# A change to a kernel

A Trainium2 kernel in Tile for eight cores. Each change is traced through the code before it is run; then its result is given, and at the end why.

## The inputs

From the reference program:

~~~python
kernel_name = 'mk_prb_d1_jaxref_r8_732617'
~~~

The reference program's inputs, by name, type and shape, before any split over the cores:

~~~text
L0_attn_x: bfloat16 [4, 1024, 256]
L0_attn_w_qkv: bfloat16 [6144, 256]
L0_attn_w_out: bfloat16 [256, 2048]
L0_ffn_up_kernel: bfloat16 [256, 1024]
L0_ffn_up_bias: bfloat16 [1024]
L0_ffn_down_kernel: bfloat16 [1024, 256]
L0_ffn_down_bias: bfloat16 [256]
~~~

## The kernel

This version passes the check below.

~~~python
import math
import numpy as np
import concourse.bass as bass
import concourse.tile as tile
from concourse import mybir
from concourse.replica_groups import get_cc_xor_peer_info
BF = mybir.dt.bfloat16
F16 = mybir.dt.float16
F32 = mybir.dt.float32
I32 = mybir.dt.int32
U16 = mybir.dt.uint16
ACT = mybir.ActivationFunctionType
ALU = mybir.AluOpType
AX = mybir.AxisListType
S = 1024
D = 256
HD = 128
NH = 8
SCALE = 1.0 / math.sqrt(HD)
SHIFT = 16.0
ORDER = [(h, q) for h in range(5) for q in range(2)] + [(h, q) for q in range(2) for h in range(5, 8)]
def input_shard_spec():
    b = ("core_a", "core_b")
    return {
        "L0_attn_x": (b, None, None),
        "L0_attn_w_out": (None, "hbm"),
        "L0_ffn_up_kernel": (None, "hbm"),
        "L0_ffn_up_bias": ("hbm",),
        "L0_ffn_down_kernel": ("hbm", None),
    }
def _tables():
    inv = 1.0 / 10000.0 ** (np.arange(0, HD, 2, dtype=np.float64) / HD)
    pos = np.arange(S).reshape(128, 8).T.reshape(-1)
    f = np.outer(inv, pos.astype(np.float64))
    cos = np.concatenate([np.cos(f), np.cos(f)], 0)
    sin = np.concatenate([np.sin(f), -np.sin(f)], 0)
    return [a.astype(np.float16) for a in (np.eye(128), cos, sin)]
def kernel(tc, ins, outs):
    nc = tc.nc
    out = outs[0]
    x, wqkv, wout = ins["L0_attn_x"], ins["L0_attn_w_qkv"], ins["L0_attn_w_out"]
    upk, upb = ins["L0_ffn_up_kernel"], ins["L0_ffn_up_bias"]
    dnk, dnb = ins["L0_ffn_down_kernel"], ins["L0_ffn_down_bias"]
    eyeh_d, cos_d, sin_d = [
        nc.inline_tensor(a, name=n) for a, n in zip(_tables(), ("eyeh_c", "cos_c", "sin_c"))
    ]
    from contextlib import ExitStack
    with ExitStack() as st:
        cst = st.enter_context(tc.sbuf_pool(name="cst", bufs=1))
        shr = st.enter_context(tc.sbuf_pool(name="shr", bufs=1))
        work = st.enter_context(tc.sbuf_pool(name="work", bufs=2))
        pps = st.enter_context(tc.sbuf_pool(name="pp", bufs=2))
        ps_s = st.enter_context(tc.psum_pool(name="ps_s", bufs=2))
        ps_o = st.enter_context(tc.psum_pool(name="ps_o", bufs=1))
        ps_m = st.enter_context(tc.psum_pool(name="ps_m", bufs=2))
        V, A, P, G = nc.vector, nc.scalar, nc.tensor, nc.gpsimd
        A.preload_act_table_set("natural_log_exp_and_others")
        x_sb = cst.tile([128, 8, D], BF, name="x_sb")
        xr = x[0].rearrange("(p t) d -> p t d", p=128)
        eyeh = cst.tile([128, 128], F16, name="eyeh")
        cos = cst.tile([128, S], F16, name="cos")
        sin = cst.tile([128, S], F16, name="sin")
        wT = cst.tile([128, 2, 24 * 128], BF, name="wT")
        woT = cst.tile([128, NH, D], BF, name="woT")
        nc.sync.dma_start(out=x_sb[:, 0:4], in_=xr[:, 0:4])
        nc.sync.dma_start(out=x_sb[:, 4:8], in_=xr[:, 4:8])
        nc.scalar.dma_start(out=eyeh[:], in_=eyeh_d[:])
        nc.scalar.dma_start(out=sin[:], in_=sin_d[:])
        nc.scalar.dma_start(out=cos[:], in_=cos_d[:])
        pid = nc.sync.partition_id()
        half = pid % 2
        def load_w(g, a, b):
            nc.sync.dma_start_transpose(
                out=wT[:, :, (g * 8 + a) * 128 : (g * 8 + b) * 128],
                in_=wqkv[bass.ds(half * 1024 + g * 2048 + a * 128, (b - a) * 128), :],
            )
        load_w(1, 0, 1)
        load_w(0, 0, 1)
        load_w(2, 0, 4)
        load_w(1, 1, 4)
        load_w(0, 1, 4)
        load_w(2, 4, 8)
        load_w(1, 4, 8)
        load_w(0, 4, 8)
        nc.sync.dma_start_transpose(out=woT[:], in_=wout[:, :])
        ff = cst.tile([128, 2048], BF, name="ff")
        nc.sync.dma_start(
            out=ff[:, 0:1024].rearrange("p (t n) -> p t n", t=2),
            in_=upk[:, :].rearrange("(t p) n -> p t n", p=128),
        )
        nc.sync.dma_start(
            out=ff[:, 1024:2048].rearrange("p (t n) -> p t n", t=4),
            in_=dnk[:, :].rearrange("(t p) n -> p t n", p=128),
        )
        ub_b = cst.tile([128, 4], BF, name="ub_b")
        with nc.allow_non_contiguous_dma("bias"):
            nc.sync.dma_start(out=ub_b[:], in_=upb[:].rearrange("(t p) -> p t", p=128))
        db_b = cst.tile([128, D], BF, name="db_b")
        nc.sync.dma_start(out=db_b[:], in_=dnb[:].partition_broadcast(128))
        ub = cst.tile([128, 4], F32, name="ub")
        db_h = cst.tile([128, D], F32, name="db_h")
        shift = cst.tile([128, 1], F32, name="shift")
        nc.gpsimd.memset(shift[:], -SHIFT)
        eps = cst.tile([128, 1], F32, name="eps")
        nc.gpsimd.memset(eps[:], 1e-5)
        st.enter_context(
            tc.manual_schedule(
                engines={
                    mybir.EngineType.PE,
                    mybir.EngineType.Activation,
                    mybir.EngineType.DVE,
                    mybir.EngineType.Pool,
                }
            )
        )
        st6 = cst.tile([128, 8, 6], F32, name="st6")
        mv = cst.tile([128, 8, 2], F32, name="mv")
        lnv = cst.tile([128, 8], F32, name="lnv")
        rstd = cst.tile([128, 8], F32, name="rstd")
        xn = cst.tile([128, 8, D], F16, name="xn")
        xnT = cst.tile([128, 2, S], F16, name="xnT")
        v_sb = cst.tile([128, 8, NH, 130], F16, name="v_sb")
        G.memset(v_sb[:, :, :, 128:129], 1.0)
        qk = cst.tile([128, 2 * NH, S], F16, name="qk")
        oT = cst.tile([128, NH, S], F16, name="oT")
        rcp = cst.tile([128, NH, 8], F32, name="rcp")
        hT = cst.tile([128, 4, S], BF, name="hT")
        yres = cst.tile([128, 8, D], F32, name="yres")
        ysend = cst.tile([128, 8, D], BF, name="ysend")
        fq = cst.tile([128, 2048], BF, name="fq")
        def ln_stats(t0, n):
            for t in range(t0, t0 + n):
                V.bn_stats(st6[:, t], x_sb[:, t])
        def ln_aggr(t0):
            for t in range(t0, t0 + 4):
                V.bn_aggr(mv[:, t], st6[:, t])
            ln_rstd(t0)
        def ln_rstd(t0):
            sl = slice(t0, t0 + 4)
            A.activation(lnv[:, sl], mv[:, sl, 1], ACT.Ln, bias=eps[:])
            A.activation(rstd[:, sl], lnv[:, sl], ACT.Exp, scale=-0.5)
        def ln_apply(t0):
            for t in range(t0, t0 + 4):
                V.tensor_scalar(
                    xn[:, t], x_sb[:, t], mv[:, t, 0:1], rstd[:, t : t + 1], ALU.subtract, ALU.mult
                )
        def xn_transpose(t0):
            pt = ps_m.tile([128, 2, 4, 128], F16, name="pt", tag="m")
            for t in range(4):
                for d in range(2):
                    P.transpose(pt[:, d, t], xn[:, t0 + t, d * 128 : (d + 1) * 128], eyeh[:])
            src = pt[:].rearrange("p d t c -> p d (t c)")
            dst = xnT[:, :, t0 * 128 : t0 * 128 + 512]
            A.activation(dst[:, 0], src[:, 0], ACT.Copy)
            V.tensor_copy(dst[:, 1], src[:, 1])
        def residual(t):
            V.scalar_tensor_tensor(yres[:, t], x_sb[:, t], 0.5, db_h[:], ALU.mult, ALU.add)
        def v_proj(g, t):
            pv = ps_m.tile([128, 512], F32, name="pv", tag="m")
            for d in range(2):
                P.matmul(
                    pv[:],
                    lhsT=xnT[:, d, t * 128 : (t + 1) * 128],
                    rhs=wT[:, d, 2048 + g * 512 : 2560 + g * 512],
                    start=d == 0,
                    stop=d == 1,
                )
            dst = v_sb[:, t, g * 4 : g * 4 + 4, 0:128]
            src = pv[:].rearrange("p (h e) -> p h e", h=4)
            if t % 2:
                V.tensor_copy(dst, src)
            else:
                A.activation(dst, src, ACT.Copy)
        raws = {}
        def qk_proj(o, n):
            if o not in raws:
                raws[o] = work.tile([128, S], F16, name="raw", tag="raw")
            pq = ps_m.tile([128, 512], F32, name="pq", tag="m")
            for d in range(2):
                P.matmul(
                    pq[:],
                    lhsT=wT[:, d, o * 128 : (o + 1) * 128],
                    rhs=xnT[:, d, n * 512 : (n + 1) * 512],
                    start=d == 0,
                    stop=d == 1,
                )
            A.activation(raws[o][:, n * 512 : (n + 1) * 512], pq[:], ACT.Copy)
        def rope(o, sl, ce, ae):
            raw = raws[o]
            w = sl.stop - sl.start
            rot = work.tile([128, S], F16, name="rot", tag="rot")
            cs = work.tile([128, S], F16, name="cs", tag="cs")
            V.tensor_tensor(rot[0:64, :w], raw[64:128, sl], sin[64:128, sl], ALU.mult)
            V.tensor_tensor(rot[64:128, :w], raw[0:64, sl], sin[0:64, sl], ALU.mult)
            ce.tensor_tensor(cs[:, :w], raw[:, sl], cos[:, sl], ALU.mult)
            ae.tensor_tensor(qk[:, o, sl], cs[:, :w], rot[:, :w], ALU.add)
        s_of, p_of, o_of = {}, {}, {}
        def unit(i):
            return ORDER[i // 4] + (i % 4,)
        def scores(i):
            scores_mm(i)
            scores_exp(i)
        def scores_mm(i):
            h, qb, p = unit(i)
            if p == 0:
                p_of[h, qb] = pps.tile([128, 8, 512], BF, name="pT", tag="pT")
            s = s_of[i] = ps_s.tile([128, 2, 512], F32, name="s", tag="s")
            for j in range(2):
                kt = 2 * p + j
                P.matmul(
                    s[:, j],
                    lhsT=qk[:, NH + h, kt * 128 : (kt + 1) * 128],
                    rhs=qk[:, h, qb * 512 : (qb + 1) * 512],
                    start=True,
                    stop=True,
                )
        def scores_exp(i):
            h, qb, p = unit(i)
            A.activation(
                p_of[h, qb][:, 2 * p : 2 * p + 2],
                s_of.pop(i)[:],
                ACT.Exp,
                bias=shift[:],
                scale=SCALE,
            )
        def values(i, kts=None):
            h, qb, p = unit(i)
            if p == 0:
                o_of[h, qb] = [
                    ps_o.tile([128, 512], F32, name=f"po{k}", tag=f"po{k}") for k in range(2)
                ]
            for k in range(2):
                values_half(h, qb, k, kts or (2 * p, 2 * p + 1))
                if p == 3:
                    normalize(h, qb, k)
        def values_half(h, qb, k, kts):
            po, pT = o_of[h, qb][k], p_of[h, qb]
            for kt in kts:
                for q in range(2):
                    qt = 2 * k + q
                    P.matmul(
                        po[:, q * 129 : q * 129 + 129],
                        lhsT=pT[:, kt, qt * 128 : (qt + 1) * 128],
                        rhs=v_sb[:, kt, h, 0:129],
                        start=(kt == 0 and q == 0),
                        stop=(kt == 7),
                        skip_group_check=True,
                    )
        on_of = {}
        def normalize(h, qb, k):
            pov = o_of[h, qb][k][:, 0:258].rearrange("p (q e) -> p q e", e=129)
            r = rcp[:, h, qb * 4 + 2 * k : qb * 4 + 2 * k + 2]
            V.reciprocal(r, pov[:, :, 128])
            if k == 0:
                on_of[h, qb] = work.tile([128, 4, 128], F16, name="on", tag="on")
            V.tensor_tensor(
                on_of[h, qb][:, 2 * k : 2 * k + 2],
                pov[:, :, 0:128],
                r.unsqueeze(2).to_broadcast([128, 2, 128]),
                ALU.mult,
            )
        def o_transpose(h, qb, qts=range(4), eng=None):
            if ORDER.index((h, qb)) < 9:
                nc.sync.dma_start_transpose(
                    out=oT[:, h, qb * 512 : (qb + 1) * 512].rearrange("p (a b) -> p a b", a=4),
                    in_=on_of[h, qb][:].rearrange("p a b -> p (a b)"),
                )
                return
            pt = ps_m.tile([128, 4, 128], F16, name="pt", tag="m")
            for qt in qts:
                P.transpose(pt[:, qt], on_of[h, qb][:, qt], eyeh[:])
            a, b = qts[0], qts[-1] + 1
            dst = oT[:, h, qb * 512 + a * 128 : qb * 512 + b * 128]
            src = pt[:, a:b].rearrange("p a b -> p (a b)")
            if eng is A:
                A.activation(dst, src, ACT.Copy)
            else:
                V.tensor_copy(dst, src)
        def quantize_ops():
            T = shr.tile([128, 64, 32], BF, name="qT", offset=0)
            X = shr.tile([128, 64, 32], BF, name="qX", offset=4096)
            B = shr.tile([128, 64, 32], BF, name="qA", offset=8192)
            N = shr.tile([128, 64, 32], BF, name="qN", offset=12288)
            L = shr.tile([128, 64, 32], BF, name="qL", offset=16384)
            am = cst.tile([128, 64], F32, name="am")
            sc = cst.tile([128, 64], F32, name="sc")
            rs = cst.tile([128, 64], F32, name="rs")
            u = lambda ap: ap.bitcast(U16)
            ops = []
            for c in range(4):
                b = slice(16 * c, 16 * c + 16)
                f = slice(512 * c, 512 * c + 512)
                t, x_, a, n, l = T[:, b], X[:, b], B[:, b], N[:, b], L[:, b]
                am_, sc_, rs_ = am[:, b], sc[:, b], rs[:, b]
                bc = lambda ap: ap.unsqueeze(2).to_broadcast([128, 16, 32])
                ops += [
                    lambda t=t, f=f: V.transpose(t.rearrange("p a b -> p (a b)"), ff[:, f]),
                    lambda t=t, am_=am_: V.tensor_reduce(
                        am_, t, AX.X, ALU.max, apply_absolute_value=True
                    ),
                    lambda am_=am_: V.tensor_scalar(am_, am_, 1e-30, None, ALU.max),
                    lambda am_=am_, sc_=sc_: V.tensor_scalar(
                        sc_.bitcast(I32), am_.bitcast(I32), 0x7F800000, None, ALU.bitwise_and
                    ),
                    lambda sc_=sc_: V.tensor_scalar(sc_, sc_, 0.25, None, ALU.mult),
                    lambda sc_=sc_, rs_=rs_: V.reciprocal(rs_, sc_),
                    lambda x_=x_, t=t, rs_=rs_: V.tensor_tensor(x_, t, bc(rs_), ALU.mult),
                    lambda x_=x_, a=a: V.tensor_scalar(u(a), u(x_), 0x7FFF, None, ALU.bitwise_and),
                    lambda n=n, a=a: V.tensor_scalar(u(n), u(a), 32.0, None, ALU.add),
                    lambda n=n: V.tensor_scalar(u(n), u(n), 0x7FC0, None, ALU.bitwise_and),
                    lambda n=n: V.tensor_scalar(n, n, 1.0, 6.0, ALU.max, ALU.min),
                    lambda l=l, a=a: V.tensor_scalar(l, a, 0.25, 0.5, ALU.is_ge, ALU.mult),
                    lambda a=a: V.tensor_scalar(a, a, 0.75, 0.5, ALU.is_ge, ALU.mult),
                    lambda l=l, a=a: V.tensor_tensor(l, l, a, ALU.add),
                    lambda n=n, l=l: V.scalar_tensor_tensor(n, n, -1.0, l, ALU.add, ALU.add),
                    lambda x_=x_: V.tensor_scalar(u(x_), u(x_), 0x8000, None, ALU.bitwise_and),
                    lambda n=n, x_=x_: V.tensor_tensor(u(n), u(n), u(x_), ALU.bitwise_or),
                    lambda t=t, n=n, sc_=sc_: V.tensor_tensor(t, n, bc(sc_), ALU.mult),
                    lambda t=t, f=f: V.transpose(fq[:, f], t.rearrange("p a b -> p (a b)")),
                ]
            return ops
        upq = fq[:, 0:1024].rearrange("p (t n) -> p t n", t=2)
        dnq = fq[:, 1024:2048].rearrange("p (t n) -> p t n", t=4)
        def ffn_up(f, n):
            ph = ps_m.tile([128, 512], F32, name="ph", tag="m")
            for d in range(2):
                P.matmul(
                    ph[:],
                    lhsT=upq[:, d, f * 128 : (f + 1) * 128],
                    rhs=xnT[:, d, n * 512 : (n + 1) * 512],
                    start=d == 0,
                    stop=d == 1,
                )
            A.activation(
                hT[:, f, n * 512 : (n + 1) * 512], ph[:], ACT.Gelu_apprx_tanh, bias=ub[:, f : f + 1]
            )
        def project(t, heads, ffn, dst):
            py = ps_m.tile([128, D], F32, name="py", tag="m")
            ts_ = slice(t * 128, (t + 1) * 128)
            mm = [(hT[:, f, ts_], dnq[:, f]) for f in range(4 if ffn else 0)]
            mm += [(oT[:, h, ts_], woT[:, h]) for h in heads]
            for k, (a, b) in enumerate(mm):
                P.matmul(py[:], lhsT=a, rhs=b, start=k == 0, stop=k == len(mm) - 1)
            V.tensor_tensor(dst[:, t], py[:], yres[:, t], ALU.add)
        def project_last(c):
            ts = (4 + 2 * c, 5 + 2 * c)
            py = ps_s.tile([128, 2, 512], F32, name="s", tag="s")[:, 0]
            for j, t in enumerate(ts):
                P.matmul(
                    py[:, j * D : (j + 1) * D],
                    lhsT=oT[:, 7, t * 128 : (t + 1) * 128],
                    rhs=woT[:, 7],
                    start=True,
                    stop=True,
                )
            sl = slice(ts[0], ts[1] + 1)
            V.tensor_tensor(
                ysend[:, sl], py.rearrange("p (a b) -> p a b", a=2), yres[:, sl], ALU.add
            )
        spans = [(0, 4), (4, 6), (6, 8)]
        pair, gath, off = [], [], 0
        for c, (t0, t1) in enumerate(spans):
            n = (t1 - t0) * D
            pair.append(shr.tile([128, n], BF, name=f"pair{c}", offset=off))
            gath.append(shr.tile([128, 4, n], BF, name=f"gath{c}", offset=off + 2 * n))
            off += 10 * n
        osum = cst.tile([128, 8, D], BF, name="osum")
        outv = out[:].rearrange("b (p t) d -> p b t d", p=128)
        groups = [list(range(8))]
        def route(arm, r, to):
            me = arm.logical - arm.logical % 8 + r
            return get_cc_xor_peer_info(me, r ^ to, node_id_4=arm.node_id_4)
        def arrivals(arm, senders, to):
            return sum(bin(route(arm, k, to).peer_dma_mask).count("1") for k in senders)
        def send(cc, arm, c, to, dst, src, sem):
            via = route(arm, arm.logical % 8, to)
            cc.remote_dma(
                dst,
                src,
                remote_sem=sem,
                pid=via.peer_pid,
                routing_id=via.peer_routing_id,
                dma_engine_mask=via.peer_dma_mask,
            )
        def flat(t, c):
            return t[:, spans[c][0] : spans[c][1]].rearrange("p a b -> p (a b)")
        def hop1(cc, chunks):
            for arm in tc.SwitchCoreId([mybir.EngineType.Pool], n=128):
                r = arm.logical % 8
                if r % 2:
                    for c in chunks:
                        send(cc, arm, c, r - 1, pair[c][:], flat(ysend, c), cc.sems[c])
                else:
                    cc.wait_entry_barrier(synchronizes=[])
                    for c in chunks:
                        cc.wait_inc(cc.sems[c], arrivals(arm, [r + 1], r), acquire=[pair[c][:]])
        def add_pair(c):
            V.tensor_tensor(flat(osum, c), flat(ysend, c), pair[c][:], ALU.add)
        def hop2(cc, chunks):
            for arm in tc.SwitchCoreId([mybir.EngineType.Pool], n=128):
                r = arm.logical % 8
                if r == 0:
                    for c in chunks:
                        n = arrivals(arm, (2, 4, 6), 0)
                        cc.wait_inc(cc.sems[3 + c], n, acquire=[gath[c][:]])
                elif r % 2 == 0:
                    for c in chunks:
                        send(cc, arm, c, 0, gath[c][:, r // 2], flat(osum, c), cc.sems[3 + c])
        def store(c):
            t0, t1 = spans[c]
            nc.scalar.dma_start(out=outv[:, 0, t0:t1], in_=osum[:, t0:t1])
            nc.sync.dma_start(
                out=outv[:, 1:4, t0:t1],
                in_=gath[c][:, 1:4].rearrange("p b (t d) -> p b t d", d=D),
            )
        ln_stats(0, 4)
        ln_aggr(0)
        ln_stats(4, 2)
        ln_apply(0)
        ln_stats(6, 2)
        xn_transpose(0)
        ln_aggr(4)
        qk_proj(NH, 0)
        qk_proj(0, 0)
        ln_apply(4)
        rope(NH, slice(0, 512), V, V)
        xn_transpose(4)
        rope(0, slice(0, 512), G, V)
        qk_proj(NH, 1)
        rope(NH, slice(512, 1024), V, V)
        v_proj(0, 0)
        v_proj(0, 1)
        scores(0)
        scores(1)
        qk_proj(0, 1)
        rope(0, slice(512, 1024), V, V)
        v_proj(0, 2)
        v_proj(0, 3)
        fill = {i: [] for i in range(64)}
        late = {i: [] for i in range(64)}
        fill[1] += [lambda: v_proj(0, 4), lambda: v_proj(0, 5)]
        fill[2] += [lambda: v_proj(0, 6), lambda: v_proj(0, 7)]
        for h, s0 in ((1, 0), (2, 6), (3, 14), (4, 22), (5, 26), (6, 30), (7, 34)):
            for k, o in enumerate((NH + h, h)):
                for n in range(2):
                    fill[s0 + 2 * k + n] += [lambda o=o, n=n: qk_proj(o, n)]
                late[s0 + 2 * k + 1] += [
                    lambda o=o, e=V if h == 1 else G: rope(o, slice(0, S), e, e)
                ]
        for t, i in enumerate((10, 11, 12, 13, 18, 19, 20, 21)):
            fill[i] += [lambda t=t: v_proj(1, t)]
        for u in range(15):
            h, qb = ORDER[u]
            fill[4 * u + 5] += [lambda h=h, qb=qb: o_transpose(h, qb)]
        for t in range(8):
            late[39 + t // 2] += [lambda t=t: residual(t)]
        qops = quantize_ops()
        i = 4
        while qops:
            for _ in range(3 if i % 4 == 0 else 2):
                if qops:
                    late[i] += [qops.pop(0)]
            i += 1
        for t, i in ((4, 48), (5, 56), (6, 59), (7, 60)):
            fill[i] += [lambda t=t: project(t, [], True, yres)]
        for t in range(4):
            fill[(52, 53, 54, 54)[t] + 1] += [lambda t=t: project(t, range(NH), True, ysend)]
        for t, i in ((4, 61), (5, 62), (6, 62), (7, 63)):
            fill[i] += [lambda t=t: project(t, range(4, 7), False, yres)]
        late[2] += [
            lambda: G.tensor_copy(ub[:], ub_b[:]),
            lambda: G.tensor_scalar(db_h[:], db_b[:], 0.5, None, ALU.mult),
        ]
        late[46] += [lambda t=t: G.memset(t[:], 0.0) for t in pair + gath]
        cc = []
        def open_exchange():
            cc.append(
                st.enter_context(
                    tc.collective(
                        replica_groups=groups, shared_outs=[e[:] for e in pair + gath], sems=6
                    )
                )
            )
        late[49] += [open_exchange]
        late[55] += [lambda: hop1(cc[0], [0])]
        late[58] += [lambda: add_pair(0), lambda: hop2(cc[0], [0])]
        late[61] += [lambda: store(0)]
        W = 44
        for i in range(64):
            if i == W:
                ffn_up(0, 0)
                ffn_up(1, 0)
                values(W)
                values(W + 1)
                scores_mm(W + 2)
                scores_mm(W + 3)
                for k in range(2, 8):
                    ffn_up(k % 4, k // 4)
                for t in range(4, 8):
                    project(t, range(4), False, yres)
                scores_exp(W + 2)
                scores_exp(W + 3)
                for f in fill[W] + fill[W + 1] + late[W] + late[W + 1]:
                    f()
                continue
            if i == W + 1:
                continue
            if i + 2 < 64:
                scores(i + 2)
            for f in fill[i]:
                f()
            if i < 62:
                values(i)
            elif i == 62:
                values_half(7, 1, 0, (4, 5))
            else:
                values_half(7, 1, 0, (6, 7))
                normalize(7, 1, 0)
                values_half(7, 1, 1, range(4, 8))
                normalize(7, 1, 1)
            for f in late[i]:
                f()
        o_transpose(7, 1, range(0, 2), A)
        project_last(0)
        o_transpose(7, 1, range(2, 4), A)
        project_last(1)
        hop1(cc[0], [1, 2])
        add_pair(1)
        add_pair(2)
        hop2(cc[0], [1, 2])
        store(1)
        store(2)
~~~

## The check

Each version is built for the chip and then run in the instruction-level simulator with its race detector on. The run must end, and the outputs must be finite and agree with the reference within bounds. A version can fail by a data race, a semaphore race, a deadlock, NaN or inf, wrong values, a read of memory that it has not written, or a refusal by the build. The simulator fills memory that was never written with NaN and refuses most reads of bytes that still belong to an earlier tile. Tile gives a tile its slot at its first write; tiles of one tag take their slots in the order in which the code first writes them, while other ready work may be reordered; a deadlock over slots is found when the kernel is built.

## Change 1, to the kernel above

~~~diff
--- before.py
+++ after.py
@@ -62,8 +62,8 @@
         sin = cst.tile([128, S], F16, name="sin")
         wT = cst.tile([128, 2, 24 * 128], BF, name="wT")
         woT = cst.tile([128, NH, D], BF, name="woT")
-        nc.sync.dma_start(out=x_sb[:, 0:4], in_=xr[:, 0:4])
-        nc.sync.dma_start(out=x_sb[:, 4:8], in_=xr[:, 4:8])
+        for t in range(0, 8, 2):
+            nc.sync.dma_start(out=x_sb[:, t : t + 2], in_=xr[:, t : t + 2])
         nc.scalar.dma_start(out=eyeh[:], in_=eyeh_d[:])
         nc.scalar.dma_start(out=sin[:], in_=sin_d[:])
         nc.scalar.dma_start(out=cos[:], in_=cos_d[:])
@@ -99,6 +99,8 @@
         nc.sync.dma_start(out=db_b[:], in_=dnb[:].partition_broadcast(128))
         ub = cst.tile([128, 4], F32, name="ub")
         db_h = cst.tile([128, D], F32, name="db_h")
+        zero = cst.tile([128, 512], F16, name="zero")
+        nc.gpsimd.memset(zero[:], 0.0)
         shift = cst.tile([128, 1], F32, name="shift")
         nc.gpsimd.memset(shift[:], -SHIFT)
         eps = cst.tile([128, 1], F32, name="eps")
@@ -117,6 +119,7 @@
         mv = cst.tile([128, 8, 2], F32, name="mv")
         lnv = cst.tile([128, 8], F32, name="lnv")
         rstd = cst.tile([128, 8], F32, name="rstd")
+        nmr = cst.tile([128, 8], F32, name="nmr")
         xn = cst.tile([128, 8, D], F16, name="xn")
         xnT = cst.tile([128, 2, S], F16, name="xnT")
         v_sb = cst.tile([128, 8, NH, 130], F16, name="v_sb")
@@ -140,10 +143,20 @@
             A.activation(lnv[:, sl], mv[:, sl, 1], ACT.Ln, bias=eps[:])
             A.activation(rstd[:, sl], lnv[:, sl], ACT.Exp, scale=-0.5)
         def ln_apply(t0):
-            for t in range(t0, t0 + 4):
+            sl = slice(t0, t0 + 4)
+            V.scalar_tensor_tensor(nmr[:, sl], mv[:, sl, 0], -1.0, rstd[:, sl], ALU.mult, ALU.mult)
+            for t in (t0 + 2, t0 + 3):
+                A.activation(
+                    xn[:, t], x_sb[:, t], ACT.Identity, bias=nmr[:, t : t + 1], scale=rstd[:, t : t + 1]
+                )
+            for t in (t0, t0 + 1):
                 V.tensor_scalar(
                     xn[:, t], x_sb[:, t], mv[:, t, 0:1], rstd[:, t : t + 1], ALU.subtract, ALU.mult
                 )
+        def warm_up():
+            pw = ps_m.tile([128, 512], F32, name="pw", tag="m")
+            for _ in range(10):
+                P.matmul(pw[:], lhsT=zero[:, 0:128], rhs=zero[:], start=True, stop=True)
         def xn_transpose(t0):
             pt = ps_m.tile([128, 2, 4, 128], F16, name="pt", tag="m")
             for t in range(4):
@@ -413,6 +426,7 @@
                 out=outv[:, 1:4, t0:t1],
                 in_=gath[c][:, 1:4].rearrange("p b (t d) -> p b t d", d=D),
             )
+        warm_up()
         ln_stats(0, 4)
         ln_aggr(0)
         ln_stats(4, 2)
@@ -429,25 +443,25 @@
         qk_proj(NH, 1)
         rope(NH, slice(512, 1024), V, V)
         v_proj(0, 0)
-        v_proj(0, 1)
         scores(0)
+        v_proj(0, 2)
         scores(1)
         qk_proj(0, 1)
+        v_proj(0, 1)
         rope(0, slice(512, 1024), V, V)
-        v_proj(0, 2)
         v_proj(0, 3)
         fill = {i: [] for i in range(64)}
         late = {i: [] for i in range(64)}
         fill[1] += [lambda: v_proj(0, 4), lambda: v_proj(0, 5)]
         fill[2] += [lambda: v_proj(0, 6), lambda: v_proj(0, 7)]
-        for h, s0 in ((1, 0), (2, 6), (3, 14), (4, 22), (5, 26), (6, 30), (7, 34)):
+        for h, s0 in ((1, 0), (2, 4), (3, 10), (4, 16), (5, 22), (6, 28), (7, 34)):
             for k, o in enumerate((NH + h, h)):
                 for n in range(2):
                     fill[s0 + 2 * k + n] += [lambda o=o, n=n: qk_proj(o, n)]
                 late[s0 + 2 * k + 1] += [
                     lambda o=o, e=V if h == 1 else G: rope(o, slice(0, S), e, e)
                 ]
-        for t, i in enumerate((10, 11, 12, 13, 18, 19, 20, 21)):
+        for t, i in enumerate((8, 9, 14, 15, 20, 21, 26, 27)):
             fill[i] += [lambda t=t: v_proj(1, t)]
         for u in range(15):
             h, qb = ORDER[u]
@@ -457,11 +471,11 @@
         qops = quantize_ops()
         i = 4
         while qops:
-            for _ in range(3 if i % 4 == 0 else 2):
+            for _ in range(1 if i % 6 in (1, 5) and i < 38 else 2):
                 if qops:
                     late[i] += [qops.pop(0)]
             i += 1
-        for t, i in ((4, 48), (5, 56), (6, 59), (7, 60)):
+        for t, i in ((4, 56), (5, 57), (6, 59), (7, 60)):
             fill[i] += [lambda t=t: project(t, [], True, yres)]
         for t in range(4):
             fill[(52, 53, 54, 54)[t] + 1] += [lambda t=t: project(t, range(NH), True, ysend)]
@@ -505,10 +519,10 @@
                 continue
             if i == W + 1:
                 continue
+            for f in fill[i]:
+                f()
             if i + 2 < 64:
                 scores(i + 2)
-            for f in fill[i]:
-                f()
             if i < 62:
                 values(i)
             elif i == 62:
~~~

### Trace

1. Hunks, in the diff's order.
 - `x_sb` loads: two DMAs become four of two row-tiles each.
 - New `zero` [128,512] F16, memset on Pool.
 - New `nmr` [128,8] F32.
 - `ln_apply`: a DVE op writes `nmr`, and two of its four tiles move to ScalarE. New `warm_up` uses a `ps_m` tile, tag "m".
 - `warm_up()` is called first.
 - `v_proj(0,1)` and `v_proj(0,2)` move in the prologue.
 - Head starts `s0` become 0,4,10,16,22,28,34. The `v_proj(1,t)` slots become 8,9,14,15,20,21,26,27.
 - `quantize_ops` pacing becomes 1 or 2 per trip. `project(4..5, [], True)` moves to 56 and 57.
 - `fill[i]` now precedes `scores(i + 2)`.

2. Loads. `range(0, 8, 2)` gives slices 0:2, 2:4, 4:6, 6:8, which cover `x_sb` once each. `bn_stats` reads tile t after the DMA that wrote it. Complete coverage, no overlap.

3. Warm-up. `zero` is written by `nc.gpsimd.memset(zero[:], 0.0)` before the matmuls read it. `pw` is 512 fp32, one 2 KiB bank. PSUM holds 2×2 banks in `ps_s`, 2 in `ps_o` and 2 in `ps_m`: 8, unchanged. Ten matmuls, each `start=True, stop=True`, overwrite one bank. The Trainium skill's TensorE page says MATMULs start and complete in program order, so the repeated writes are ordered. `pw` has no reader, so its slot waits only on PE. Operands are F16 on both sides, 128 columns stationary, 512 moving: legal.

4. `ln_apply`. `nmr = (mean * -1) * rstd`, then `Identity(rstd*x + nmr)` equals `(x-mean)*rstd`. For t0=0, ScalarE writes tiles 2 and 3 and DVE writes 0 and 1; for t0=4, 6,7 and 4,5. All four are written before `xn_transpose`. `bias` and `scale` are [128,1] fp32 pointers, legal there. `nmr[:, sl]` is written by DVE before ScalarE reads it. On ScalarE, the second `ln_apply` follows the Ln and Exp of `ln_aggr(4)`, and those need DVE statistics issued earlier. Values agree and no engine waits backwards.

5. Space: the additions are 1,024 + 32 bytes. The listed tiles come to about 186,800 bytes per partition against roughly 208 KiB, so space is ample.

6. Prologue. `scores(0)` and `scores(1)` read K columns 0:512 and Q columns 0:512, roped earlier. `values(0)` needs V tiles 0,1 and `values(1)` needs 2,3; all four precede the loop. Tiles 4,5 are in `fill[1]` and 6,7 in `fill[2]`, used by `values(2)` and `values(3)`. The written order holds.

7. Heads. First scores are issued at i = 6 (head 1), 14 (2), 22 (3), 30 (4), 38 (5), 42 (6), and in the W block as unit 46's successor, 48, at i=46 (7). Their last ropes are in late 3, 7, 13, 19, 25, 31, 37. Every rope precedes its use. `raw` has two slots: for head 2, `raws[10]` at fill 4 replaces `raws[9]`, whose rope was at late 1; `raws[2]` at fill 6 replaces `raws[1]`, roped at late 3. For head 7, fill 34 replaces a raw roped at late 29. `v_proj(1,7)` at 27 precedes `values(32)`, the first use of head 4.

8. Does `fill` before `scores` create a slot cycle? At i=2: PE runs V tiles 6,7, then `scores(4)`, then `values(2)`; ScalarE copies tile 6, then the exp; DVE copies tile 7. `scores(4)` needs slot `s` of `scores(2)`, whose exp is earlier. At i=61: `fill[61]` holds `o_transpose` of u=14 first, then `project(4, range(4, 7), ...)`, so `oT` is written before it is read. u=14 was normalized at `values(59)`. At 53 the u=12 transpose likewise precedes `project(0, ...)`. All new edges point backwards in the written order.

9. Quantize count: 19×4 = 76 ops. Trips 4..37 number 34, of which 5,7,11,13,17,19,23,25,29,31,35,37 give one, so 68−12 = 56. The other 20 take ten trips, 38..47. `ffn_up` at 44 reads `fq` 0:1024, the first 38 ops: done. The first `dnq` read is fill 53, after 47. Down weights are therefore complete in time.

10. The end at 47 collides with `late[46] += [lambda t=t: G.memset(t[:], 0.0) for t in pair + gath]`. The q tiles and pair/gath share `shr` bytes: `qN` chunk 3 is 15360..16384, exactly `pair[2]`; `qT` 0..4096 holds `pair[0]` and part of `gath[0]`. Late 46 runs ops 72 and 73, then the memsets; late 47 runs op 74 (`V.tensor_tensor(t, n, bc(sc), ALU.mult)`) and the final transpose. Do the memsets erase `qN` before op 74 reads it?

11. A tile gets its bytes at its first write, and an older tile's release depends on all its accessors, ops 74 and 75 included. So the Pool memset must wait for DVE op 75. Is that a cycle? Between late 46 and late 47 DVE runs only normalization for `values(47)`, fed by PE and ScalarE; Pool's last ropes were at late 37, and DVE needs no Pool result there. Pool's next use is `open_exchange` at late 49 and `hop1` at late 55. With each engine holding its own order, Pool idles briefly and proceeds. If the manual schedule placed instructions in one global order, this would deadlock in the build; nothing printed says so.

12. Exchange: `ysend` 0..3 is complete by fill 55, before `hop1(cc[0], [0])`. `project(5, [], True)` at 57 and its successor at 62 keep the `yres` order. Semaphore counts are untouched.

13. Weighing: all moved reads still follow their writers. The riskiest access is the Pool memset over `pair`/`gath`, written ahead of the last two quantize ops; it closes by the first-write slot rule, with DVE having no wait on Pool at that point. The forecast is a pass; a slot deadlock at build is the chief alternative.

Verdict before the run: it passes the check (chance of passing: 57 in 100).

### Result

The version passed the check.

## Why change 1 passed

A near version read memory that it had not written, or went out of bounds:

~~~text
concourse.bass_interp.WorkerFailure: Worker process crashed during simulation: 1 (exit code 1), 2 (exit code 1), 3 (exit code 1), 4 (exit code 1), 5 (exit code 1), 6 (exit code 1), 7 (exit code 1), 8 (exit code 1)
Worker 1 raised RuntimeError: Attempt to read data for sbuf tensor fq_172 (id: 34) accessed memory that's uninitialized
(The other workers' errors are in this exception's `raised`, and on stderr.)
~~~

From that version to this one:

~~~diff
--- before.py
+++ after.py
@@ -472,5 +472,5 @@
         i = 4
         while qops:
-            for _ in range(2 - i % 2):
+            for _ in range(1 if i % 6 in (1, 5) and i < 38 else 2):
                 if qops:
                     late[i] += [qops.pop(0)]
~~~

What the near version got wrong is when `fq` is completed. `while qops` spreads 4×19 = 76 ops over the trips, and the last is the transpose into `fq[:, f]` for columns 1536:2048. `dnq` covers 1024:2048, and its first reader is `project(0, range(NH), True, ysend)` in `fill[53]`.

`for _ in range(1 if i % 6 in (1, 5) and i < 38 else 2)` places 56 ops in trips 4 to 37 and 20 in trips 38 to 47. Op 76 is therefore written in `late[47]`, before that reader. `upq` needs 38 ops by trip 44, and 68 have been written by then.

The near version's `range(2 - i % 2)` gives three ops per two trips: 75 by `late[53]` and the last in `late[54]`. `fill[53]` then reads columns 1536:2048 with no writer in front of it, so no dependency exists. The message, uninitialized data in `fq_172`, fits; the matmuls of `project(0, ...)` with `f` of 2 and 3 are the first in the written order to read those columns.

The rule: Tile orders a read only behind writes traced before it, and the check refuses most reads of unwritten bytes.

On a chip. No chip run of this version is shown, and a pass in the simulator leaves that open.

The trace in hindsight. The forecast was right. Step 9 decided it: 76 ops, 56 by trip 37, finished at 47, first `dnq` read at fill 53. Those counts hold on recount, as do the byte sum of step 5 and the overlap of step 10.

Step 7 is false in "in the W block as unit 46's successor, 48, at i=46": the W block issues only units 46 and 47 through `scores_mm`, and unit 48 is issued by the ordinary trip 46. The conclusion stands, since head 7's last rope is at late 37.

Step 8's list for i=2 is incomplete: `fill[2]` also holds `qk_proj(1, 0)`, whose matmuls and ScalarE copy come between V tile 7 and `scores(4)`. Its `raw` and `ps_m` slots wait only on work written earlier, so no cycle arises.

Step 11 rested on a guess about one global order. The result settles it: the `pair + gath` memset, written before the last two quantize ops, caused no slot deadlock here.

To carry over. When a change re-paces a list of deferred ops over loop trips, count the trip that gets the last op and compare it with the first trip that reads its output, including whether the reader's list runs before the writer's within a trip.
